# A change to a kernel

A Trainium2 kernel in Tile for eight cores. Each change is traced through the code before it is run; then its result is given, and at the end why.

## The inputs

From the reference program:

~~~python
kernel_name = 'mk_vit_tower_d1_tok_img256_r4_f80869'
~~~

The reference program's inputs, by name, type and shape, before any split over the cores:

~~~text
x: bfloat16 [16, 1, 224, 224]
L0_tok_W: bfloat16 [64, 64]
L0_tok_b: bfloat16 [64]
L0_attn_W_ih: bfloat16 [64, 64]
L0_attn_W_hh: bfloat16 [64, 64]
L0_attn_b_ih: bfloat16 [64]
L0_attn_b_hh: bfloat16 [64]
L0_ffn_gate_w: bfloat16 [64, 16]
L0_ffn_gate_b: bfloat16 [16]
L0_ffn_w1: bfloat16 [16, 64, 128]
L0_ffn_b1: bfloat16 [16, 128]
L0_ffn_w2: bfloat16 [16, 128, 64]
L0_ffn_b2: bfloat16 [16, 64]
L0_ffn_gamma: bfloat16 [64]
L0_ffn_beta: bfloat16 [64]
~~~

## The kernel

This version passes the check below. Lines that stand in the diff are not repeated here, as marked.

~~~python
from contextlib import ExitStack
import ml_dtypes
import numpy as np
import concourse.bass as bass
from concourse import mybir
F32 = mybir.dt.float32
BF16 = mybir.dt.bfloat16
F16 = mybir.dt.float16
ACTF = mybir.ActivationFunctionType
ALU = mybir.AluOpType
PSUM = bass.MemoryType.PSUM
T, E = 16, 16
CH = [(0, 4), (4, 4), (8, 4), (12, 4)]
EPS = 1e-5
def input_shard_spec():
    return {"x": (None, None, ("core_a", "core_b"), "hbm")}
def _constants():
    q = np.zeros((64, 64), np.float64)
    for m in range(63):
        q[m, : m + 1] = 1.0
        q[m, m + 1] = -(m + 1)
        q[m] /= np.sqrt((m + 1) * (m + 2))
    qt = q.T
    c = np.zeros((128, 6, 128), np.float64)
    c[:64, 0, :64] = qt
    c[:64, 0, 64:] = qt
    c[64, 0, 63] = 1.0
    c[64, 0, 127] = 1.0
    c[:, 1, :] = np.eye(128)
    for j in range(2):
        s = slice(64 * j, 64 * j + 64)
        c[64 * j : 64 * j + 63, 2, j] = 1.0 / 64
        c[64 * j : 64 * j + 64, 2, 2 + j] = 1.0 / 64
        c[s, 3, s] = qt
        c[s, 4, s] = q
        c[s, 5, :64] = np.eye(64)
        c[s, 5, 64:] = np.eye(64)
    return c.reshape(128, 768).astype(np.float16)
def _selectors():
    c = np.zeros((68, 17, 128), np.float16)
    for j in range(2):
        for e in range(17):
# ... lines 43 to 48 stand in the diff
def _body(tc, ins, outs):
# ... lines 50 to 64 stand in the diff
        ps = ctx.enter_context(tc.tile_pool(name="ps", bufs=1, space=PSUM))
        dp = ctx.enter_context(tc.tile_pool(name="dp", bufs=1, space=bass.MemoryType.DRAM))
# ... lines 67 to 73 stand in the diff
            PE.matmul(o, lhsT=lhsT, rhs=rhs, start=True, stop=True)
        xin = sb([112, 8, 112], BF16, "xin")
        identb = sb([128, 128], BF16, "identb")
        cstA = sb([128, 3, 128], F16, "cstA")
        cstB = sb([128, 3, 128], F16, "cstB")
        sel = sb([68, 17, 128], F16, "sel")
        W = sb([64, 2, 64], BF16, "W")
        Wih = sb([64, 64], BF16, "Wih")
        Whh = sb([64, 2, 64], BF16, "Whh")
        bcol = sb([65, 1], BF16, "bcol")
        bhc = sb([128, 1], BF16, "bhc")
        boc = sb([128, 1], BF16, "boc")
        gamb = sb([128, 1], BF16, "gamb")
        w1r = sb([65, 16, 128], BF16, "w1r")
        gwr = sb([64, 16], BF16, "gwr")
        gbr = sb([98, 16], BF16, "gbr")
        w2r = sb([128, 16, 64], BF16, "w2r")
        b2r = sb([128, 2, 64], BF16, "b2r")
        def two(name):
            return ins[name][:, :].unsqueeze(1).broadcast_to([64, 2, 64])
        def col(name):
            return ins[name][:].unsqueeze(1)
        dum = sb([1, 2], F32, "dum")
        nhalf = sb([98, 4], F32, "nhalf")
        WqB = sb([128, 128], F16, "WqB")
        WTB = sb([128, 128], BF16, "WTB")
        WhhB = sb([128, 128], BF16, "WhhB")
        WihB = sb([128, 128], F16, "WihB")
        gqB = sb([128, 32], F16, "gqB")
        GG = [sb([98, 2, 128], F16, f"GG{k}") for k in range(2)]
        c3 = cdram[:, :].rearrange("p (s c) -> p s c", s=6)
        SP.dma_start(out=xin[:], in_=ins["x"][:, 0].rearrange("t (i p) w -> (t i) p w", p=8))
        ACT.dma_start(out=cstA[:], in_=c3[:, 0:3])
        DVE.memset(dum[:, 0:1], 0.0)
        ACT.activation(out=dum[:, 1:2], in_=dum[:, 0:1], func=ACTF.Tanh)
        SP.dma_start(out=W[:], in_=two("L0_tok_W"))
        for t_ in (WqB, WihB, WhhB, WTB, gqB, b2r):
            DVE.memset(t_[:], 0.0)
        DVE.memset(bcol[64:65, :], 1.0)
        POOL.dma_start(out=bcol[0:64, :], in_=col("L0_tok_b"))
        SP.dma_start(out=Wih[:], in_=ins["L0_attn_W_ih"][:, :])
        SP.dma_start(out=Whh[:], in_=two("L0_attn_W_hh"))
        POOL.dma_start(out=bhc[0:64, :], in_=col("L0_attn_b_ih"))
        POOL.dma_start(out=bhc[64:128, :], in_=col("L0_attn_b_hh"))
        SP.dma_start(out=w1r[0:64], in_=ins["L0_ffn_w1"].rearrange("e h f -> h e f"))
        SP.dma_start(out=w1r[64:65], in_=ins["L0_ffn_b1"][:, :].unsqueeze(0))
        SP.dma_start(out=cstB[:], in_=c3[:, 3:6])
        SP.dma_start(out=w2r[:], in_=ins["L0_ffn_w2"].rearrange("e f h -> f e h"))
        SP.dma_start(out=gwr[:], in_=ins["L0_ffn_gate_w"][:, :])
        SP.dma_start(out=gbr[:], in_=ins["L0_ffn_gate_b"][:].unsqueeze(0).broadcast_to([98, 16]))
        SP.dma_start(out=sel[:], in_=sdram[:, :].rearrange("p (s c) -> p s c", s=17))
        SP.dma_start(out=b2r[34:50, 0, :], in_=ins["L0_ffn_b2"][:, :])
        SP.dma_start(out=b2r[51:67, 1, :], in_=ins["L0_ffn_b2"][:, :])
        for j in (0, 64):
            SP.dma_start(out=gamb[j : j + 64, :], in_=col("L0_ffn_gamma"))
        SP.dma_start(out=boc[0:64, :], in_=col("L0_ffn_beta"))
        SP.dma_start(out=boc[64:128, :], in_=col("L0_tok_b"))
        SP.dma_start(out=identb[:], in_=idram[:, :])
        POOL.memset(nhalf[:], -0.5)
        for k in range(2):
            POOL.memset(GG[k][:], 0.0)
            POOL.memset(GG[k][:, :, 50:51], 1.0)
            POOL.memset(GG[k][:, :, 67:68], 1.0)
        C1, IDH = cstA[:, 0, :], cstA[:, 1, :]
        V12, V3 = cstA[:, 2, 0:2], cstA[:, 2, 2:4]
# ... lines 139 to 198 stand in the diff
        def eps_add(v_ps, n, name):
            vs = wk.tile([98, 2 * n], F32, name=f"vs{name}", tag=f"vs{n}")
            DVE.tensor_scalar(out=vs[:], in0=v_ps, scalar1=EPS, scalar2=None, op0=ALU.add)
            return vs
        def rsqrt(vs, n, name, dt):
            rs = wk.tile([98, 2 * n], dt, name=f"rs{name}", tag=f"rs{n}{dt}")
            POOL.tensor_tensor(out=rs[:], in0=vs[:], in1=nhalf[:, 0 : 2 * n], op=ALU.pow)
            return rs
        def spread(rs, b_ps, n):
            for k in range(n):
                for j in range(2):
                    mm1(
                        b_ps[64 * j : 64 * j + 64, 98 * k : 98 * k + 98],
                        rs[:, 2 * k + j : 2 * k + j + 1].broadcast_to([98, 64]), IDH[0:98, 0:98],
                    )
        u1 = [sb([128, 196], F16, f"u1_{g}") for g in range(4)]
# ... lines 215 to 320 stand in the diff
        for c, (t0, n) in enumerate(CH):
# ... lines 322 to 396 stand in the diff
                        in0=L["th"][:].rearrange("n (k a) e -> n k a e", a=2)[:, :, a, :],
# ... lines 398 to 417 stand in the diff
                        in_=gdr[c][r0:r1, :].rearrange("e n -> (e n)").unsqueeze(0)
# ... lines 419 to 560 stand in the diff
                        (SP, ACT if t0 + n == T else SP)[tl].dma_start(
# ... lines 562 to 589 stand in the diff
~~~

## The check

Each version is built for the chip and then run in the instruction-level simulator with its race detector on. The run must end, and the outputs must be finite and agree with the reference within bounds. A version can fail by a data race, a semaphore race, a deadlock, NaN or inf, wrong values, a read of memory that it has not written, or a refusal by the build. The simulator fills memory that was never written with NaN and refuses most reads of bytes that still belong to an earlier tile. Tile gives a tile its slot at its first write; tiles of one tag take their slots in the order in which the code first writes them, while other ready work may be reordered; a deadlock over slots is found when the kernel is built.

## Change 1, to the kernel above

~~~diff
--- before.py
+++ after.py
@@ -43,6 +43,53 @@
             c[17 * j + e, e, 64 * j : 64 * j + 63] = 1.0
             c[34 + 17 * j + e, e, 64 * j + 63] = 1.0
     return c.reshape(68, 17 * 128)
+class Planner:
+    TAIL = dict(PE=0.18, ACT=0.14, DVE=0.13, POOL=0.08, SP=0.0)
+    def __init__(self):
+        self.ops = []
+        self.done = {}
+        self.slots = dict(z=4, m=2, y0=1, y1=1)
+    def ready(self, **at):
+        self.done.update(at)
+    def op(self, name, pri, eng, fn, after="", take=(), give=(), tail=None):
+        self.ops.append((pri, len(self.ops), name, eng, fn, after.split(), take, give, tail))
+    def run(self):
+        todo = sorted(self.ops, key=lambda o: o[:2])
+        free = dict.fromkeys(self.TAIL, 0.0)
+        events = []
+        now, order = 0.0, []
+        while todo:
+            for e in [e for e in events if e[0] <= now]:
+                events.remove(e)
+                for tag in e[1]:
+                    self.slots[tag] += 1
+            started = False
+            for o in todo:
+                pri, _, name, eng, fn, after, take, give, tail = o
+                if any(self.done.get(a, 1e9) > now for a in after):
+                    continue
+                if any(self.slots[t] < take.count(t) for t in take):
+                    continue
+                idle = [e for e in eng if free[e] <= now]
+                if not idle:
+                    continue
+                e = min(idle, key=lambda x: eng[x])
+                for t in take:
+                    self.slots[t] -= 1
+                free[e] = now + eng[e]
+                end = free[e] + (self.TAIL[e] if tail is None else tail)
+                self.done[name] = end
+                if give:
+                    events.append((end, give))
+                todo.remove(o)
+                order.append(o)
+                fn(e)
+                started = True
+                break
+            if not started:
+                later = [t for t in list(free.values()) + list(self.done.values()) + [e[0] for e in events] if t > now]
+                assert later, [o[2] for o in todo][:20]
+                now = min(later)
 def kernel(tc, ins, outs):
     with tc.manual_schedule():
         _body(tc, ins, outs)
@@ -50,15 +97,12 @@
     nc = tc.nc
     out = outs[0]
     PE, ACT, DVE, POOL, SP = nc.tensor, nc.scalar, nc.vector, nc.gpsimd, nc.sync
+    ENG = dict(ACT=ACT, DVE=DVE, POOL=POOL)
     cdram = nc.inline_tensor(_constants(), name="kconst")
     sdram = nc.inline_tensor(_selectors(), name="ksel")
     idram = nc.inline_tensor(np.eye(128).astype(ml_dtypes.bfloat16), name="kident")
-    plan = []
-    def at(t, fn, *a, **k):
-        plan.append((t, len(plan), lambda: fn(*a, **k)))
-    def run():
-        for _, _, fn in sorted(plan, key=lambda p: p[:2]):
-            fn()
+    plan = Planner()
+    op = plan.op
     with ExitStack() as ctx:
         pool = ctx.enter_context(tc.tile_pool(name="sb", bufs=1))
         wk = ctx.enter_context(tc.tile_pool(name="wk", bufs=2))
@@ -67,7 +111,7 @@
         def sb(shape, dt, name):
             return pool.tile(shape, dt, name=name)
         def bank(name, tag, shape=(128, 512), dt=F32):
-            return ps.tile(list(shape), dt, name=name, tag=tag, bufs=4 if tag == "z" else 1)
+            return ps.tile(list(shape), dt, name=name, tag=tag, bufs=dict(z=4, m=2).get(tag, 1))
         def mm(o, lhsT, rhs, start, stop):
             PE.matmul(o, lhsT=lhsT, rhs=rhs, start=start, stop=stop, skip_group_check=True)
         def mm1(o, lhsT, rhs):
@@ -139,60 +183,72 @@
         QTB, QB, DUP = cstB[:, 0, :], cstB[:, 1, :], cstB[:, 2, :]
         Wd = W[:].rearrange("d a k -> d (a k)")
         Whd = Whh[:].rearrange("d a k -> d (a k)")
-        def blk(dst, src, w=64, e1=DVE.tensor_copy, e2=DVE.tensor_copy):
-            e1(out=dst[0:64, 0:w], in_=src[0:64])
-            e2(out=dst[64:128, w : 2 * w], in_=src[64:128])
+        def cp(e, out, in_):
+            (ACT.copy if e == "ACT" else ENG[e].tensor_copy)(out=out, in_=in_)
+        EITHER = lambda n: dict(ACT=0.055 + n / 1200, DVE=0.066 + n / 960)
+        S = {}
+        def blk_ops(name, pri, dst, src, after, w=64, give=()):
+            for j in range(2):
+                op(
+                    f"{name}{j}", pri, EITHER(w),
+                    lambda e, j=j: cp(e, dst[64 * j : 64 * j + 64, w * j : w * j + w], src()[64 * j : 64 * j + 64]),
+                    after + (f" {name}0" if j else ""), give=give if j else (),
+                )
+        plan.ready(
+            xin=2.85, cstA=3.2, W=3.3, bcol=3.2, bhc=4.0, Wih=3.8, Whh=4.4, w1r=6.1, cstB=6.4, w2r=7.9,
+            gwr=8.0, gbr=8.1, sel=9.2, b2r=9.2, gamb=10.2, boc=11.4, identb=11.9,
+        )
         xp = sb([112, 7, 2, 8, 8], BF16, "xp")
         xT = sb([128, T, 7, 7], BF16, "xT")
         ihT = sb([64, 64], BF16, "ihT")
-        S = {}
-        def xp_copy(a, cp):
-            cp(
+        for a in range(2):
+            op(f"xp{a}", 0, dict(DVE=0.185), lambda e, a=a: DVE.tensor_copy(
                 out=xp[:, :, a],
                 in_=xin[:].rearrange("n p (j a q) -> n j a p q", a=2, q=8)[:, :, a],
-            )
-        def wq():
+            ), "xin")
+        def wq(e):
             S["wq"] = bank("wq", "y0")
             mm1(S["wq"][:, 0:64], Wd, C1[0:64, 0:64])
-            blk(WqB, S["wq"][:, 0:64])
+        op("wq", 0, dict(PE=0.054), wq, "W cstA", ["y0"])
+        blk_ops("WqB", 0, WqB, lambda: S["wq"][:, 0:64], "wq", give=["y0"])
         def transposes(h):
             j0, j1 = ((0, 4), (4, 7))[h]
-            S["xt", h] = bank(f"xt{h}", "z", (128, 4, 112))
-            for j in range(j0, j1):
-                mm1(
-                    S["xt", h][:, j - j0, :], xp[:, j].rearrange("n a p q -> n (a p q)"),
-                    IDH[0:112, 0:112],
-                )
-        def xT_copy(h, t0, t1, cp):
+            def fn(e):
+                S["xt", h] = bank(f"xt{h}", "z", (128, 4, 112))
+                for j in range(j0, j1):
+                    mm1(
+                        S["xt", h][:, j - j0, :], xp[:, j].rearrange("n a p q -> n (a p q)"),
+                        IDH[0:112, 0:112],
+                    )
+            op(f"tr{h}", 0, dict(PE=0.094 * (j1 - j0)), fn, "xp0 xp1 cstA", ["z"])
+        def xT_copy(h, t0, t1, eng, pri):
             j0, j1 = ((0, 4), (4, 7))[h]
-            src = S["xt", h][:, 0 : j1 - j0, 7 * t0 : 7 * t1]
-            cp(
-                out=xT[:, t0:t1, :, j0:j1].rearrange("k t i j -> k (t i) j"),
-                in_=src.rearrange("k j n -> k n j"),
+            op(
+                f"xT{h}{t0}", pri, {k: v for k, v in EITHER(7 * (t1 - t0) * (j1 - j0)).items() if k in eng},
+                lambda e: cp(
+                    e, xT[:, t0:t1, :, j0:j1].rearrange("k t i j -> k (t i) j"),
+                    S["xt", h][:, 0 : j1 - j0, 7 * t0 : 7 * t1].rearrange("k j n -> k n j"),
+                ),
+                f"tr{h}" + (f" xT{h}0" if t0 else ""), give=["z"] if t0 else [],
             )
-        def wih_a():
+        for h in range(2):
+            transposes(h)
+            xT_copy(h, 0, 4, ("DVE", "ACT")[h], 0)
+            xT_copy(h, 4, 16, ("DVE", "ACT")[h], 2)
+        def wi(e):
             S["wi"] = bank("wi", "y1")
             mm1(S["wi"][0:64, 0:64], Wih[:], IDH[0:64, 0:64])
-            ACT.copy(out=ihT[:], in_=S["wi"][0:64, 0:64])
-        def wih_b():
-            S["wh"] = bank("wh", "y1")
+            mm1(S["wi"][:, 64:128], Whd, IDH[0:64, 0:64])
+        def wh(e):
+            S["wh"] = bank("wh", "z")
             mm1(S["wh"][:, 0:64], C1[0:64, :], ihT[:])
-            mm1(S["wh"][:, 64:128], Whd, IDH[0:64, 0:64])
-            blk(WihB, S["wh"][:, 0:64])
-            blk(WhhB, S["wh"][:, 64:128])
+        op("wi", 3, dict(PE=0.11), wi, "Wih Whh cstA", ["y1"])
+        op("ihT", 3, EITHER(64), lambda e: cp(e, ihT[:], S["wi"][0:64, 0:64]), "wi")
+        blk_ops("WhhB", 4, WhhB, lambda: S["wi"][:, 64:128], "wi ihT", give=["y1"])
+        op("wh", 3, dict(PE=0.054), wh, "ihT", ["z"])
+        blk_ops("WihB", 3, WihB, lambda: S["wh"][:, 0:64], "wh", give=["z"])
         def xTs(t0, n):
             return xT[:, t0 : t0 + n].rearrange("k t i j -> k (t i j)")
-        at(2.81, xp_copy, 0, DVE.tensor_copy)
-        at(2.82, xp_copy, 1, DVE.tensor_copy)
-        at(2.9, wq)
-        at(3.3, transposes, 0)
-        at(3.6, transposes, 1)
-        at(3.9, xT_copy, 0, 0, 4, DVE.tensor_copy)
-        at(4.1, xT_copy, 1, 0, 4, ACT.copy)
-        at(4.15, xT_copy, 0, 4, 16, DVE.tensor_copy)
-        at(4.3, xT_copy, 1, 4, 16, ACT.copy)
-        at(4.35, wih_a)
-        at(5.5, wih_b)
         def var_mm(sq, var_w, v_ps, n):
             for k in range(n):
                 mm1(v_ps[:, 2 * k : 2 * k + 2], sq[:, 98 * k : 98 * k + 98], var_w)
@@ -215,106 +271,121 @@
         def bias_q(o, n):
             return (o, C1[0:65, :], bcol[:].broadcast_to([65, n]))
         def ln1(g):
-            def h_mm():
+            def h_mm(e):
                 S["h", g] = bank(f"h{g}", "z", (128, 196))
                 mm(*bias_q(S["h", g][:], 196), True, False)
                 mm(S["h", g][:], WqB[:], xTs(4 * g, 4), False, True)
-            def square():
-                S["sq", g] = wk.tile([128, 196], BF16, name=f"sqa{g}", tag="sq")
+            def square(e):
+                S["sq", g] = wk.tile([128, 196], BF16, name=f"sqa{g}", tag=f"sqa{g}", bufs=1)
                 ACT.activation(out=S["sq", g][:], in_=S["h", g][:], func=ACTF.Square)
-            def v1_copy():
+            def v1_copy(e):
                 S["v1", g] = wk.tile([128, 196], F32, name=f"v1_{g}", tag=f"v1_{g}", bufs=1)
-                DVE.tensor_copy(out=S["v1", g][:], in_=S["h", g][:])
-            def var():
+                cp(e, S["v1", g][:], S["h", g][:])
+            def var(e):
                 S["vb", g] = bank(f"vb{g}", "m")
                 var_mm(S["sq", g], V12, S["vb", g][0:98, 0:4], 2)
-            def eps():
+            def eps(e):
                 S["vs", g] = eps_add(S["vb", g][0:98, 0:4], 2, f"a{g}")
-            def pw():
+            def pw(e):
                 S["rs", g] = rsqrt(S["vs", g], 2, f"a{g}", F16)
-            def spr():
+            def spr(e):
                 S["sp", g] = bank(f"sp{g}", "z", (128, 196))
                 spread(S["rs", g], S["sp", g], 2)
-            def mul():
+            def mul(e):
                 DVE.tensor_tensor(out=u1[g][:], in0=S["v1", g][:], in1=S["sp", g][:], op=ALU.mult)
-            def x_part():
-                if g % 2 == 0:
-                    S["rnn", g // 2] = bank(f"rnn{g // 2}", ("r", "y0")[g // 2], (128, 8, 49))
-                    mm(
-                        S["rnn", g // 2][:].rearrange("k t n -> k (t n)"), DUP,
-                        bhc[:].broadcast_to([128, 392]), True, False,
-                    )
+            def x_bias(e):
+                S["rnn", g // 2] = bank(f"rnn{g // 2}", ("m", "y0")[g // 2], (128, 8, 49))
+                mm(
+                    S["rnn", g // 2][:].rearrange("k t n -> k (t n)"), DUP,
+                    bhc[:].broadcast_to([128, 392]), True, False,
+                )
+            def x_part(e):
                 dst = S["rnn", g // 2][:, 4 * (g % 2) : 4 * (g % 2) + 4].rearrange("k t n -> k (t n)")
                 mm(dst, WihB[:], u1[g][:], False, False)
-            at((4.43, 4.65, 5.6, 5.75)[g], h_mm)
-            at((4.78, 5.0, 5.95, 6.3)[g], square)
-            at((5.03, 6.05, 7.5, 7.85)[g], v1_copy)
-            at((5.13, 5.3, 6.3, 6.65)[g], var)
-            at((5.42, 5.6, 6.6, 7.55)[g], eps)
-            at((5.62, 6.61, 7.6, 8.6)[g], pw)
-            at((6.75, 7.72, 8.75, 9.75)[g], spr)
-            at((7.2, 8.2, 9.2, 10.2)[g], mul)
-            at((7.6, 8.6, 9.6, 10.6)[g], x_part)
-        T_R = 7.95
-        SR = 0.5
+            p = (0.5, 5, 8, 10)[g]
+            op(f"h{g}", p, dict(PE=0.33), h_mm, f"bcol WqB1 xT00 xT10" + (" xT04 xT14" if g else ""), ["z"])
+            op(f"sqa{g}", p, dict(ACT=0.214), square, f"h{g}")
+            op(f"v1{g}", p + 0.3, EITHER(196), v1_copy, f"h{g} sqa{g}", give=["z"])
+            op(f"va{g}", p, dict(PE=0.1), var, f"sqa{g}", ["m"])
+            op(f"ea{g}", p, dict(DVE=0.069), eps, f"va{g}", give=["m"])
+            op(f"pa{g}", p, dict(POOL=0.983), pw, f"ea{g}" + (f" pa{g - 1}" if g else ""))
+            op(f"sp{g}", p, dict(PE=0.33), spr, f"pa{g} cstA", ["z"])
+            op(f"u{g}", p, dict(DVE=0.273), mul, f"sp{g} v1{g}", give=["z"])
+            if g % 2 == 0:
+                op(f"xb{g // 2}", p, dict(PE=0.33), x_bias, "bhc cstB " + ("ea0" if g == 0 else "ea3"), (["m"], ["y0"])[g // 2])
+            op(f"x{g}", p, dict(PE=0.163), x_part, f"u{g} WihB1 xb{g // 2}")
         for g in range(4):
             ln1(g)
         R = [sb([128, n, 49], F16, f"R{c}") for c, (t0, n) in enumerate(CH)]
         where = [(c, t - t0) for c, (t0, n) in enumerate(CH) for t in range(t0, t0 + n)]
         def rnn_step(t):
-            dst = S["rnn", t // 8][:, t % 8, :]
+            dst = lambda: S["rnn", t // 8][:, t % 8, :]
+            def step(e):
+                c, tl = where[t - 1]
+                mm(dst(), WhhB[:], R[c][:, tl, :], False, True)
+            def tanh(e):
+                c, tl = where[t]
+                ACT.activation(out=R[c][:, tl, :], in_=dst(), func=ACTF.Tanh)
             if t:
-                c, tl = where[t - 1]
-                mm(dst, WhhB[:], R[c][:, tl, :], False, True)
-            c, tl = where[t]
-            ACT.activation(out=R[c][:, tl, :], in_=dst, func=ACTF.Tanh)
+                op(f"rm{t}", 0, dict(PE=0.041), step, f"r{t - 1} x{t // 4} WhhB1")
+            op(
+                f"r{t}", 0, dict(ACT=0.092), tanh, f"rm{t}" if t else "x0",
+                give=["m"] if t == 7 else ["y0"] if t == 15 else [],
+            )
         for t in range(T):
-            at(T_R + SR * t, rnn_step, t)
+            rnn_step(t)
         w1q = sb([128, 16, 128], F16, "w1q")
         gbf = sb([98, 4, 16], F32, "gbf")
         w2c = sb([128, 16, 64], BF16, "w2c")
+        w2s = sb([128, 16], F32, "w2s")
+        w2m = sb([128, 16], F32, "w2m")
+        b2s = sb([128, 2], F32, "b2s")
+        b2m = sb([128, 2], F32, "b2m")
         b2c = sb([128, 2, 64], F32, "b2c")
         b2h = sb([128, 128], F16, "b2h")
         gamf = sb([128, 1], F32, "gamf")
         def w1_prep(k):
-            p_ = bank(f"w1p{k}", "z")
-            mm1(p_[:], C1[0:65, :], w1r[:, 4 * k : 4 * k + 4, :].rearrange("h e f -> h (e f)"))
-            w1d = w1q[:, 4 * k : 4 * k + 4, :].rearrange("h e f -> h (e f)")
-            if k % 2:
-                DVE.tensor_scalar(out=w1d, in0=p_[:], scalar1=0.5, scalar2=None, op0=ALU.mult)
-            else:
-                ACT.mul(out=w1d, in_=p_[:], mul=0.5)
-        def gq_prep():
-            p_ = bank("gqp", "y1")
-            mm1(p_[:, 0:16], C1[0:64, :], gwr[:])
-            blk(gqB, p_[:, 0:16], 16)
-            POOL.tensor_copy(out=gbf[:], in_=gbr[:].unsqueeze(1).broadcast_to([98, 4, 16]))
-        def center(dst, src, n, name):
-            s_ = sb([128, n], F32, f"cs{name}")
-            DVE.reduce_sum(out=s_[:], in_=src, axis=mybir.AxisListType.X)
-            POOL.tensor_scalar(out=s_[:], in0=s_[:], scalar1=1.0 / 64, scalar2=None, op0=ALU.mult)
-            POOL.tensor_tensor(
-                out=dst, in0=src, in1=s_[:].unsqueeze(2).broadcast_to([128, n, 64]), op=ALU.subtract
-            )
-        def w2_prep():
-            center(w2c[:], w2r[:], 16, "w2")
-        def b2_prep():
-            center(b2c[:], b2r[:], 2, "b2")
-            POOL.tensor_scalar(
-                out=b2h[:], in0=b2c[:].rearrange("k a h -> k (a h)"), scalar1=0.5, scalar2=None,
-                op0=ALU.mult,
-            )
-            POOL.tensor_copy(out=gamf[:], in_=gamb[:])
-        def wt_prep():
-            p_ = bank("wtp", "z")
-            mm1(p_[:, 0:64], Wd, IDH[0:64, 0:64])
-            blk(WTB, p_[:, 0:64])
+            def m_(e):
+                S["w1", k] = bank(f"w1p{k}", "z")
+                mm1(S["w1", k][:], C1[0:65, :], w1r[:, 4 * k : 4 * k + 4, :].rearrange("h e f -> h (e f)"))
+            def c_(e):
+                w1d = w1q[:, 4 * k : 4 * k + 4, :].rearrange("h e f -> h (e f)")
+                if e == "DVE":
+                    DVE.tensor_scalar(out=w1d, in0=S["w1", k][:], scalar1=0.5, scalar2=None, op0=ALU.mult)
+                else:
+                    ACT.mul(out=w1d, in_=S["w1", k][:], mul=0.5)
+            op(f"w1m{k}", 12 + 0.5 * k, dict(PE=0.43), m_, "w1r", ["z"])
+            op(f"w1q{k}", 12 + 0.5 * k, EITHER(512), c_, f"w1m{k}", give=["z"])
         for k in range(4):
-            at((5.95, 6.4, 7.1, 8.1)[k], w1_prep, k)
-        at(8.7, gq_prep)
-        at(11.05, w2_prep)
-        at(13.65, b2_prep)
-        at(14.55, wt_prep)
+            w1_prep(k)
+        def gqm(e):
+            S["gq"] = bank("gqp", "z")
+            mm1(S["gq"][:, 0:16], C1[0:64, :], gwr[:])
+        op("gqm", 9, dict(PE=0.03), gqm, "gwr", ["z"])
+        blk_ops("gqB", 9, gqB, lambda: S["gq"][:, 0:16], "gqm", 16, give=["z"])
+        op("gbf", 9, dict(POOL=0.18), lambda e: POOL.tensor_copy(
+            out=gbf[:], in_=gbr[:].unsqueeze(1).broadcast_to([98, 4, 16])), "gbr")
+        def center(dst, src, s_, m_, a, b, name, pri, after):
+            n = b - a
+            op(f"{name}a", pri, dict(DVE=0.07 + n * 0.067), lambda e: DVE.reduce_sum(
+                out=s_[:, a:b], in_=src[:, a:b], axis=mybir.AxisListType.X), after)
+            op(f"{name}b", pri, dict(POOL=0.2), lambda e: POOL.tensor_scalar(
+                out=m_[:, a:b], in0=s_[:, a:b], scalar1=1.0 / 64, scalar2=None, op0=ALU.mult), f"{name}a")
+            op(f"{name}c", pri, dict(POOL=0.1 + n * 0.115), lambda e: POOL.tensor_tensor(
+                out=dst[:, a:b], in0=src[:, a:b],
+                in1=m_[:, a:b].unsqueeze(2).broadcast_to([128, n, 64]), op=ALU.subtract), f"{name}b")
+        for k in range(4):
+            center(w2c, w2r, w2s, w2m, 4 * k, 4 * k + 4, f"w2{k}", 14 + 0.3 * k, "w2r")
+        center(b2c, b2r, b2s, b2m, 0, 2, "b2", 17, "b2r")
+        op("b2h", 17, dict(POOL=0.49), lambda e: POOL.tensor_scalar(
+            out=b2h[:], in0=b2c[:].rearrange("k a h -> k (a h)"), scalar1=0.5, scalar2=None, op0=ALU.mult),
+            "b2c")
+        op("gamf", 18, dict(POOL=0.12), lambda e: POOL.tensor_copy(out=gamf[:], in_=gamb[:]), "gamb")
+        def wtm(e):
+            S["wt"] = bank("wtp", "z")
+            mm1(S["wt"][:, 0:64], Wd, IDH[0:64, 0:64])
+        op("wtm", 17, dict(PE=0.054), wtm, "r7", ["z"])
+        blk_ops("WTB", 17, WTB, lambda: S["wt"][:, 0:64], "wtm", give=["z"])
         v16 = [sb([128, 49 * n], F16, f"v16_{c}") for c, (t0, n) in enumerate(CH)]
         gT = [sb([128, 49 * n], F16, f"gT{c}") for c, (t0, n) in enumerate(CH)]
         gB, gdr = {}, {}
@@ -322,75 +393,75 @@
             if c:
                 gB[c] = sb([128, 17, 49 * n], F16, f"gB{c}")
                 gdr[c] = dp.tile([68, 49 * n], F16, name=f"gdr{c}")
-        def gate(c, t):
+        def gate(c, p):
             t0, n = CH[c]
             cw, nk = 49 * n, n // 2
             G = 2 * nk
             L = {}
-            EW = DVE if c < 2 else POOL
             gg = GG[c % 2]
             sc = gg[:, 0:nk, 0:34].rearrange("n k (a e) -> n k a e", a=2)
             gp = gg[:, 0:nk, 34:68].rearrange("n k (a e) -> n k a e", a=2)
-            def q_mm():
-                L["q"] = bank(f"q{c}", "y1" if c == 1 else "m")
+            def q_mm(e):
+                L["q"] = bank(f"q{c}", "m")
                 L["qp"], L["vp"] = L["q"][:, 0:cw], L["q"][0:98, 200 : 200 + G]
                 mm(*bias_q(L["qp"], cw), True, False)
                 mm(L["qp"], WqB[:], xTs(t0, n), False, False)
                 mm(L["qp"], QTB, R[c][:].rearrange("k t n -> k (t n)"), False, True)
-            def v_copy():
-                DVE.tensor_copy(out=v16[c][:], in_=L["qp"])
-            def square():
+            def v_copy(e):
+                cp(e, v16[c][:], L["qp"])
+            def square(e):
                 L["sq"] = wk.tile([128, cw], BF16, name=f"sqb{c}", tag="sqb")
-                EW.tensor_tensor(out=L["sq"][:], in0=v16[c][:], in1=v16[c][:], op=ALU.mult)
-            def var():
+                ENG[e].tensor_tensor(out=L["sq"][:], in0=v16[c][:], in1=v16[c][:], op=ALU.mult)
+            def logits(e):
                 for k in range(nk):
                     mm1(
                         L["q"][0:98, 256 + 32 * k : 288 + 32 * k], v16[c][:, 98 * k : 98 * k + 98],
                         gqB[:],
                     )
+            def var(e):
                 var_mm(L["sq"], V12, L["vp"], nk)
-            def eps():
+            def eps(e):
                 L["vs"] = eps_add(L["vp"], nk, f"b{c}")
-            def pw():
+            def pw(e):
                 L["rs"] = rsqrt(L["vs"], nk, f"b{c}", F32)
                 L["rs4"] = L["rs"][:].rearrange("n (k a) -> n k a", k=nk)
-            def rs_col():
+            def rs_col(e):
                 POOL.tensor_copy(out=sc[:, :, :, 16], in_=L["rs4"])
-            def scale():
+            def scale(e):
                 L["lr"] = wk.tile([98, G, 16], F32, name=f"lr{c}", tag="lr")
                 DVE.tensor_tensor(
                     out=L["lr"][:],
                     in0=L["q"][0:98, 256 : 256 + 16 * G].rearrange("n (g e) -> n g e", g=G),
                     in1=L["rs"][:].unsqueeze(2).broadcast_to([98, G, 16]), op=ALU.mult,
                 )
-            def bias():
+            def bias(e):
                 L["lg"] = wk.tile([98, G, 16], F32, name=f"lg{c}", tag="lg")
-                EW.tensor_tensor(out=L["lg"][:], in0=L["lr"][:], in1=gbf[:, 0:G], op=ALU.add)
-            def top():
+                ENG[e].tensor_tensor(out=L["lg"][:], in0=L["lr"][:], in1=gbf[:, 0:G], op=ALU.add)
+            def top(e):
                 L["mx"] = wk.tile([98, G, 8], F32, name=f"mx{c}", tag="mx")
                 for k in range(G):
                     DVE.max(out=L["mx"][:, k, :], in_=L["lg"][:, k, :])
-            def mean():
+            def mean(e):
                 L["sm"] = wk.tile([98, G], F32, name=f"sm{c}", tag="sm")
-                EW.tensor_tensor(
+                ENG[e].tensor_tensor(
                     out=L["sm"][:], in0=L["mx"][:, :, 0], in1=L["mx"][:, :, 1], op=ALU.add
                 )
-            def mask():
+            def mask(e):
                 L["mk"] = wk.tile([98, G, 16], F32, name=f"mk{c}", tag="mk")
                 DVE.tensor_tensor(
                     out=L["mk"][:], in0=L["lg"][:],
                     in1=L["mx"][:, :, 1:2].broadcast_to([98, G, 16]), op=ALU.is_ge,
                 )
-            def diff():
+            def diff(e):
                 L["dl"] = wk.tile([98, G, 16], F32, name=f"dl{c}", tag="dl")
                 DVE.scalar_tensor_tensor(
                     out=L["dl"][:], in0=L["sm"][:].unsqueeze(2).broadcast_to([98, G, 16]),
                     scalar=-0.5, in1=L["lg"][:], op0=ALU.mult, op1=ALU.add,
                 )
-            def tanh():
+            def tanh(e):
                 L["th"] = wk.tile([98, G, 16], F32, name=f"th{c}", tag="th")
                 ACT.activation(out=L["th"][:], in_=L["dl"][:], func=ACTF.Tanh)
-            def plain():
+            def plain(e):
                 for a in range(2):
                     DVE.scalar_tensor_tensor(
                         out=gp[:, :, a, 0:16],
@@ -398,20 +469,20 @@
                         scalar=1.0, in1=L["mk"][:].rearrange("n (k a) e -> n k a e", a=2)[:, :, a, :],
                         op0=ALU.add, op1=ALU.mult,
                     )
-            def scaled():
-                EW.tensor_tensor(
+            def scaled(e):
+                ENG[e].tensor_tensor(
                     out=sc[:, :, :, 0:16], in0=gp[:, :, :, 0:16],
                     in1=L["rs4"].unsqueeze(3).broadcast_to([98, nk, 2, 16]), op=ALU.mult,
                 )
-            def trans():
-                L["t"] = bank(f"t{c}", "r" if c in (1, 2) else "m", (128, cw))
+            def trans(e):
+                L["t"] = bank(f"t{c}", "m", (128, cw))
                 for k in range(nk):
                     mm1(L["t"][:, 98 * k : 98 * k + 98], gg[:, k, :], IDH[0:98, 0:98])
-            def g_copy():
-                ACT.copy(out=gT[c][:], in_=L["t"][:])
-            def put():
+            def g_copy(e):
+                cp(e, gT[c][:], L["t"][:])
+            def put(e):
                 SP.dma_start(out=gdr[c][:], in_=gT[c][0:68, :])
-            def get(j):
+            def get(e, j):
                 for r0, r1, d0, d1 in ((17 * j, 17 * j + 17, 0, 63), (34 + 17 * j, 51 + 17 * j, 63, 64)):
                     SP.dma_start(
                         out=gB[c][64 * j + d0 : 64 * j + d1].rearrange("p e n -> p (e n)"),
@@ -419,142 +490,169 @@
                         .broadcast_to([d1 - d0, 17 * cw]),
                     )
             slow = 1.0 if c < 2 else 1.15
-            for dt, fn in (
-                (0.23, q_mm), (0.58, v_copy), (0.95, square), (1.28, var), (1.55, eps), (1.75, pw),
-                (2.84, rs_col), (2.83, scale), (3.08, bias), (3.35, top), (3.83, mean), (3.9, mask),
-                (4.04, diff), (4.3, tanh), (4.58, plain), (4.92, scaled), (5.18, trans), (5.52, g_copy),
-            ):
-                at(t + dt * slow, fn)
+            DP = (lambda d, pl: dict(DVE=d)) if c == 0 else (lambda d, pl: dict(POOL=pl))
+            f = n / 4
+            N = lambda s: f"{s}{c}"
+            last = t0 + n - 1
+            op(N("q"), p, dict(PE=0.5 * f), q_mm, f"r{last} cstB bcol WqB1", ["m"])
+            op(N("v"), p, dict(DVE=0.066 + 0.2 * f) if c == 0 else EITHER(cw), v_copy, N("q"))
+            op(N("s"), p, DP(0.171, 0.51), square, N("v"))
+            op(N("l"), p, dict(PE=0.06), logits, N("v") + " gqB1")
+            op(N("va_"), p, dict(PE=0.1), var, N("s") + " " + N("l"))
+            op(N("e"), p, dict(DVE=0.069), eps, N("va_"))
+            op(N("p"), p, dict(POOL=0.34 + 0.64 * f), pw, N("e"))
+            op(N("rc"), p + 0.1, dict(POOL=0.126), rs_col, N("p") + (f" tt{c - 2}" if c > 1 else ""))
+            op(N("sc"), p, dict(DVE=0.135), scale, N("p"), give=["m"])
+            op(N("bi"), p, DP(0.135, 0.275), bias, N("sc") + " gbf")
+            op(N("tp"), p, dict(DVE=0.085 * G), top, N("bi"))
+            op(N("mn"), p, DP(0.073, 0.154), mean, N("tp"))
+            op(N("mk"), p + 0.05, dict(DVE=0.135), mask, N("tp"))
+            op(N("df"), p, dict(DVE=0.135), diff, N("mn"))
+            op(N("th"), p, dict(ACT=0.147), tanh, N("df"))
+            op(N("pl"), p, dict(DVE=0.204), plain, N("th") + " " + N("mk") + (f" tt{c - 2}" if c > 1 else ""))
+            op(N("sd"), p, DP(0.135, 0.25), scaled, N("pl"))
+            op(N("tt"), p, dict(PE=0.17), trans, N("sd") + " " + N("rc"), ["m"])
+            op(N("gT"), p, EITHER(cw), g_copy, N("tt"), give=["m"])
             if c:
-                at(t + 5.9 * slow, put)
-                at(t + 5.9 * slow + 2.0, get, 0)
-                at(t + 5.9 * slow + 2.05, get, 1)
-        def moe(c, t, P, tx):
+                op(N("put"), p, dict(SP=0.57), put, N("gT"), tail=1.5)
+                op(N("get0"), p, dict(SP=1.2), lambda e: get(e, 0), N("put"), tail=2.9)
+                op(N("get1"), p, dict(SP=1.2), lambda e: get(e, 1), N("put") + " " + N("get0"), tail=2.9)
+        def moe(c, p0, P):
             t0, n = CH[c]
             cw = 49 * n
             ge = 392 // cw
             NG = 16 // ge
             L = {}
-            def xs_alloc():
+            def xs_alloc(e):
                 L["xs"] = wk.tile([128, 17, cw], F16, name=f"xs{c}", tag=f"xs{n}")
-            def xs_psum(e0, ne):
-                b_ = bank(f"gb{c}_{e0}", "z", (128, ge, cw))
-                for e in range(ne):
-                    mm1(b_[:, e], sel[:, e0 + e, :], gT[c][0:68, :])
+            def spread_gates(e, e0, ne):
+                L["gb", e0] = bank(f"gb{c}_{e0}", "z", (128, ge, cw))
+                for i in range(ne):
+                    mm1(L["gb", e0][:, i], sel[:, e0 + i, :], gT[c][0:68, :])
+            def xs_psum(e, e0, ne):
+                b_ = L["gb", e0]
                 DVE.tensor_tensor(
                     out=L["xs"][:, e0 : e0 + ne, :],
                     in0=v16[c][:].unsqueeze(1).broadcast_to([128, ne, cw]), in1=b_[:, 0:ne], op=ALU.mult,
                 )
-            def xs_sbuf(e0, ne):
+            def xs_sbuf(e, e0, ne):
                 DVE.tensor_tensor(
                     out=L["xs"][:, e0 : e0 + ne, :],
                     in0=v16[c][:].unsqueeze(1).broadcast_to([128, ne, cw]),
                     in1=gB[c][:, e0 : e0 + ne, :], op=ALU.mult,
                 )
-            def first(p):
-                if p == 0:
-                    L["y"] = [bank(f"y{c}_{r}", f"y{r}", (128, cw)) for r in range(2)]
+            def first(e, p):
                 L["z", p] = [bank(f"z{c}_{p}_{j}", "z", (128, ge, cw)) for j in range(2)]
                 for el in range(ge):
-                    e = ge * p + el
+                    x = ge * p + el
                     for j in range(2):
                         for f in range(2):
                             mm(
                                 L["z", p][j][64 * f : 64 * f + 64, el],
-                                w1q[64 * j : 64 * j + 64, e, 64 * f : 64 * f + 64],
-                                L["xs"][64 * j : 64 * j + 64, e, :], True, True,
+                                w1q[64 * j : 64 * j + 64, x, 64 * f : 64 * f + 64],
+                                L["xs"][64 * j : 64 * j + 64, x, :], True, True,
                             )
-            def evac(p, j):
+            def evac(e, p, j):
                 h_ = wk.tile([128, ge * cw], BF16, name=f"h{c}_{p}_{j}", tag="h", bufs=8)
                 L["h", p, j] = h_
                 hd = h_[:].rearrange("f (e n) -> f e n", e=ge)
-                if c and j == 1 and p % 2 == 1:
+                if e == "DVE":
                     DVE.tensor_relu(out=hd, in_=L["z", p][j][:])
                 else:
                     ACT.activation(out=hd, in_=L["z", p][j][:], func=ACTF.Relu)
-            def second(p):
+            def second(e, p):
+                if p == 0:
+                    L["y"] = [bank(f"y{c}_{r}", f"y{r}", (128, cw)) for r in range(2)]
                 for el in range(ge):
-                    e = ge * p + el
+                    x = ge * p + el
                     for j in range(2):
                         for r in range(2):
                             mm(
                                 L["y"][r][64 * j : 64 * j + 64, :],
-                                w2c[64 * r : 64 * r + 64, e, :],
+                                w2c[64 * r : 64 * r + 64, x, :],
                                 L["h", p, j][64 * r : 64 * r + 64, el * cw : (el + 1) * cw],
-                                e == 0, e == 15 and r == 1,
+                                x == 0, x == 15 and r == 1,
                             )
-            def rest():
+            def rest(e):
                 mm(L["y"][0][:], b2h[:], gT[c][:], False, False)
                 mm(L["y"][0][:], QB, L["xs"][:, 16, :], False, True)
+            N = lambda s, *a: f"{s}{c}" + "".join(f"_{x}" for x in a)
+            sem = 392 / 1200
+            for p in range(NG):
+                ne = ge if p < NG - 1 or c == 0 else ge + 1
+                pr = p0 + p * P
+                if c == 0:
+                    op(N("gb", p), pr - 1.0, dict(PE=sem), lambda e, p=p: spread_gates(e, ge * p, ge), N("gT") + " sel", ["z"])
+                    op(N("xs", p), pr - 1.0, dict(DVE=0.477), lambda e, p=p: (xs_alloc(e) if p == 0 else None, xs_psum(e, ge * p, ge)), N("gb", p), give=["z"])
+                else:
+                    op(N("xs", p), pr - 1.5, dict(DVE=0.07 + 0.102 * ne * n / 4), lambda e, p=p, ne=ne: (xs_alloc(e) if p == 0 else None, xs_sbuf(e, ge * p, ne)),
+                       N("get0") + " " + N("get1") + " " + N("v") + (f" rest{c - 2}" if c > 1 else ""))
+                op(N("f", p), pr, dict(PE=sem), lambda e, p=p: first(e, p), N("xs", p) + f" w1q{(ge * p) // 4}" + (" " + N("f", p - 1) if p else ""), ["z", "z"])
+                for j in range(2):
+                    op(N("h", p, j), pr + 0.3, EITHER(392), lambda e, p=p, j=j: evac(e, p, j), N("f", p), give=["z"])
+                op(N("s_", p), pr + 1.0, dict(PE=sem), lambda e, p=p: second(e, p),
+                   N("h", p, 0) + " " + N("h", p, 1) + f" w2{(ge * p) // 4}c" + (" " + N("s_", p - 1) if p else ""), ["y0", "y1"] if p == 0 else [])
+            pe = p0 + NG * P
             if c == 0:
-                at(tx, xs_alloc)
-                for p in range(NG):
-                    at(tx + max(0, p - 1) * P, xs_psum, ge * p, ge)
-                at(tx + NG * P, xs_psum, 16, 1)
-            else:
-                at(tx, xs_alloc)
-                for p in range(NG):
-                    ne = ge if p < NG - 1 else ge + 1
-                    at(tx + (p + 0.5) * P, xs_sbuf, ge * p, ne)
-            for p in range(NG):
-                at(t + p * P, first, p)
-                at(t + p * P + 0.4, evac, p, 0)
-                at(t + p * P + 0.41, evac, p, 1)
-                at(t + (p + 2) * P + 0.05, second, p)
-            at(t + (NG + 1) * P + 0.1, rest)
+                op(N("gb", "u"), pe - 1.0, dict(PE=sem / 2), lambda e: spread_gates(e, 16, 1), N("gT") + " sel", ["z"])
+                op(N("xs", "u"), pe - 1.0, dict(DVE=0.27), lambda e: xs_psum(e, 16, 1), N("gb", "u") + " " + N("xs", 0), give=["z"])
+            op(N("rest"), pe + 1.0, dict(PE=0.33), rest, N("s_", NG - 1) + " b2h " + (N("xs", "u") if c == 0 else N("xs", NG - 1)))
             return L
         mine = [sb([98, n // 2, 128], BF16, f"mine{c}") for c, (t0, n) in enumerate(CH)]
         recv = [[sb([14, 8, 896], BF16, f"recv{c}_{k}") for k in range(n // 2)] for c, (t0, n) in enumerate(CH)]
-        def finish(c, t, M, cc):
+        def finish(c, p, M, cc):
             t0, n = CH[c]
             cw, nk = 49 * n, n // 2
             L = {}
-            def res():
-                L["b"] = bank(f"ob{c}", "r")
+            def res(e):
+                L["b"] = bank(f"ob{c}", "m")
                 L["hr"], L["vp"] = L["b"][:, 256 : 256 + cw], L["b"][0:98, 200 : 200 + 2 * nk]
                 mm(L["hr"], DUP, boc[:].broadcast_to([128, cw]), True, False)
                 mm(L["hr"], WTB[:], xTs(t0, n), False, False)
                 mm(L["hr"], IDH, R[c][:].rearrange("k t n -> k (t n)"), False, True)
-            def half():
+            def half(e):
                 L["y1"] = wk.tile([128, cw], F32, name=f"y1_{c}", tag="y1")
-                ACT.copy(out=L["y1"][:], in_=M["y"][1][:])
-            def total():
+                cp(e, L["y1"][:], M["y"][1][:])
+            def total(e):
                 L["yy"] = wk.tile([128, cw], F32, name=f"yy{c}", tag="yy")
                 DVE.tensor_tensor(out=L["yy"][:], in0=L["y1"][:], in1=M["y"][0][:], op=ALU.add)
-            def square():
+            def square(e):
                 L["sq"] = wk.tile([128, cw], BF16, name=f"sqc{c}", tag="sqc")
-                ACT.activation(out=L["sq"][:], in_=L["yy"][:], func=ACTF.Square)
-            def var():
+                if e == "ACT":
+                    ACT.activation(out=L["sq"][:], in_=L["yy"][:], func=ACTF.Square)
+                else:
+                    DVE.tensor_tensor(out=L["sq"][:], in0=L["yy"][:], in1=L["yy"][:], op=ALU.mult)
+            def var(e):
                 var_mm(L["sq"], V3, L["vp"], nk)
-            def eps():
+            def eps(e):
                 L["vs"] = eps_add(L["vp"], nk, f"c{c}")
-            def pw():
+            def pw(e):
                 L["rs"] = rsqrt(L["vs"], nk, f"c{c}", F16)
-            def spr():
+            def spr(e):
                 spread(L["rs"], L["b"][:, 0:cw], nk)
-            def norm():
+            def norm(e):
                 L["t1"] = wk.tile([128, cw], F32, name=f"t1{c}", tag="t1")
                 DVE.scalar_tensor_tensor(
                     out=L["t1"][:], in0=L["yy"][:], scalar=gamf[:, 0:1], in1=L["b"][:, 0:cw],
                     op0=ALU.mult, op1=ALU.mult,
                 )
-            def add():
+            def add(e):
                 L["o"] = wk.tile([128, cw], BF16, name=f"o{c}", tag="o")
                 DVE.tensor_tensor(out=L["o"][:], in0=L["t1"][:], in1=L["hr"], op=ALU.add)
-            def trans():
-                L["op"] = bank(f"op{c}", "r", (98, nk, 128), BF16)
+            def trans(e):
+                L["op"] = bank(f"op{c}", "m", (98, nk, 128), BF16)
                 for k in range(nk):
                     PE.transpose(L["op"][:, k, :], L["o"][:, 98 * k : 98 * k + 98], identb[:])
-            def m_copy():
-                ACT.copy(out=mine[c][:], in_=L["op"][:])
-            def send():
+            def m_copy(e):
+                cp(e, mine[c][:], L["op"][:])
+            def send(e):
                 L["inc"] = 0
                 for k in range(nk):
                     L["inc"] += cc.remote_dma_broadcast_einops(
                         recv[c][k][:], mine[c][:, k, :], remote_sem=cc.sems[c],
                         repeat="R (p j) f -> S p R (j f)", sizes={"j": 7},
                     )
-            def store():
+            def store(e):
                 cc.wait_inc(cc.sems[c], L["inc"], acquire=[r[:] for r in recv[c]])
                 for k in range(nk):
                     for tl in range(2):
@@ -562,28 +660,33 @@
                             out=out[t0 + 2 * k + tl].rearrange("(a i b j) d -> i a (b j d)", a=4, i=7, b=2),
                             in_=recv[c][k][7 * tl : 7 * tl + 7].rearrange("i (a b) f -> i a (b f)", a=4),
                         )
-            slow = 1.0 if t0 + n == T else 1.2
-            for dt, fn in (
-                (-0.2, res), (0.0, half), (0.36, total), (0.78, square), (1.2, var), (1.45, eps),
-                (1.65, pw), (2.75, spr), (3.15, norm), (3.6, add), (4.05, trans), (4.4, m_copy),
-                (4.8, send), (7.2, store),
-            ):
-                at(t + dt * slow, fn)
+            N = lambda s: f"{s}{c}"
+            f = n / 4
+            last = t0 + n - 1
+            near = f"s_{c}_{16 // (392 // cw) - 2}"
+            op(N("res"), p - 0.5, dict(PE=0.5 * f), res, f"r{last} boc cstB WTB1 {near}", ["m"])
+            op(N("hf"), p, EITHER(cw), half, N("rest"), give=["y1"])
+            op(N("to"), p, dict(DVE=0.273), total, N("hf"), give=["y0"])
+            op(N("sq"), p, dict(ACT=0.257, DVE=0.28), square, N("to"))
+            op(N("vc"), p, dict(PE=0.1), var, N("sq") + " " + N("res"))
+            op(N("ec"), p, dict(DVE=0.069), eps, N("vc"))
+            op(N("pc"), p, dict(POOL=0.34 + 0.64 * f), pw, N("ec"))
+            op(N("spr"), p, dict(PE=0.33 * f), spr, N("pc"))
+            op(N("no"), p, dict(DVE=0.333), norm, N("spr") + " gamf")
+            op(N("ad"), p, dict(DVE=0.273), add, N("no"), give=["m"])
+            op(N("to_"), p, dict(PE=0.15), trans, N("ad") + " identb", ["m"])
+            op(N("mc"), p, EITHER(256 * f), m_copy, N("to_"), give=["m"])
+            op(N("send"), p, dict(POOL=0.2), send, N("mc"), tail=3.5)
+            op(N("st"), p, dict(SP=0.57 * n / (2 if last == T - 1 else 1)), store, N("send"))
         with tc.collective(
             replica_groups=[list(range(8))], shared_outs=[r[:] for rc in recv for r in rc], sems=len(CH)
         ) as cc:
-            tm = T_R + 3 * SR + 6.9
+            P = 0.75
+            tm = 16.5
             for c, (t0, n) in enumerate(CH):
-                P = 0.86 if c == 0 else 0.75
-                tg = (T_R + 3 * SR, T_R + 7 * SR + 0.6, 15.2, 20.6)[c]
-                gate(c, tg)
                 NG = 16 // (392 // (49 * n))
-                tx = tm - 0.9
-                if c:
-                    got = tg + 5.9 * (1.0 if c < 2 else 1.15) + 5.3
-                    tm = max(got + 0.6, tm)
-                    tx = max(tm - 0.75 * NG * P, got)
-                M = moe(c, tm, P, tx)
-                finish(c, tm + (NG + 2.3) * P, M, cc)
+                gate(c, (4, 13, 18, 24)[c])
+                M = moe(c, tm, P)
                 tm += NG * P
-            run()
+                finish(c, 0 if c == len(CH) - 1 else tm + 4, M, cc)
+            plan.run()
~~~

### Trace

1. Diff hunks, in order.
   - `Planner` replaces hand-set times: it fixes emission order from estimated times, with `slots = dict(z=4, m=2, y0=1, y1=1)`.
   - `bank` gets `bufs=dict(z=4, m=2).get(tag, 1)`; tag `r` disappears.
   - Setup: `cp`, `blk_ops`, `xp`, `wq`, transposes, `wi`/`wh`. `Whd` now goes into the `wi` bank.
   - `ln1`: square tags become `sqa{g}`, bufs 1. `x_bias` is split from `x_part`; rnn banks are `m` and `y0`.
   - Weight preparation: w2 is centred in four slices, with separate sum and mean tiles.
   - `gate`, `moe`, `finish`: dependency strings, `take` and `give` lists. `y0`/`y1` are first written in `second`.
   - The driver sets `tm = 16.5`, `P = 0.75`, then `plan.run()`.

2. PSUM total: 4 z + 2 m + y0 + y1 = 8 banks. Every tile has at most 2 KiB per partition: 512 fp32 in `w1p`, 392 in `z`, 452 columns reached in `ob`. The Trainium skill's PSUM page gives eight 2 KiB banks, so the banks fit exactly.

3. Is every `give` on the last reader?
   - `wq` is released by `WqB1`, which waits for `WqB0`.
   - `wi` is read by `ihT`, `WhhB0` and `WhhB1`; `"wi ihT"` makes the last one final.
   - `xt{h}` is released by `xT{h}4`, after `xT{h}0`.
   - `h{g}` is released by `v1{g}`, whose string is `f"h{g} sqa{g}"`.
   - Bank `q{c}` is read by `v`, `e` and `sc`; `sc` follows `p`, `e`, `va_`, and `va_` follows `s` and `l`.
   - `ob{c}` is released by `ad`, behind `no`, `spr`, `pc`, `ec`.
   - `y1` goes at `hf`, `y0` at `to`; both follow `rest`.
   No reader comes after its release.

4. Can the planner's own `assert later` fire through hold-and-wait? A `z` holder needs only a copy, relu or multiply to release, never another bank. An `m` holder `q` reaches `sc` without another `m`. rnn 0 holds one `m` until `r7`, and `x1` needs `va1`, which uses the other `m` and returns it at `ea1`. `s_{c}_0` takes `y0` and `y1` together. No bank cycle exists in the plan.

5. Accumulation bits. The skill says that a `first_mm` clears bits over the bank and the written quadrants. In `rnn`, `x_bias` starts all 392 columns once; `x_part` and `step` use start False, and nothing else starts there. In `q{c}` the three matmuls of `qp` are emitted in one function, before `logits` and `var`, which start afresh. In `ob`, `hr` is complete inside `res` before `vc` or `spr`. In `y`, `x == 0` starts the two 64-partition halves separately, which are different quadrants. The sums survive.

6. Are producers always emitted first?
   - `f_p` uses experts 2p and 2p+1 and names `w1q{(2p)//4}`; p=0 gives 0, p=3 gives 1, p=7 gives 3.
   - `second` names `w2{...}c` with the same arithmetic.
   - `rest` names `xs{c}_7`, which for c≥1 has `ne = ge + 1` and so writes row 16; for c=0 it names `xs0_u`.
   - `xs_alloc` runs at p=0. For c=0 `gb0_0` has the lowest priority number and goes first; for c≥1 all eight become ready together and `xs_0` sorts first.
   - `scaled` and `plain` reuse `GG[c % 2]` and wait for `tt{c-2}`; `rc` does too.
   - `xs{c}` waits for `rest{c-2}`, the last reader of its slot.
   These closures are explicit.

7. Operands. POOL variants in `square`, `bias`, `mean`, `scaled` and `center` touch SBUF only, which the skill requires because GpSimd cannot access PSUM. `cp` is given ACT or DVE wherever the source is PSUM. `k in eng` with `eng="DVE"` selects exactly one key. DVE in `moe` reads one PSUM tensor at a time; `total` reads SBUF `y1` and PSUM `y0`. All are legal.

8. SBUF tags the planner does not model: `vs2`, `rs2`, `h`. `vs2` has two slots. On the estimates `pa1` is emitted before `ea3`, since `va3` waits for an `m`. Even if that order flipped, `ea3` on DVE would wait for `pa1` on POOL, which needs only `ea1` and `pa0`. This cannot become a cycle.

9. `rs2` float32: `p3` reuses the slot of `p1`, still read by `sd1`, both on POOL. From `p1` to `sd1` the plan needs about 1.06+0.27+0.36+0.47+0.23+0.27+0.29+0.33 = 3.3 us. `p3` follows `r15`, eight steps after `r7` at 0.453 each, so at least 3.6 us later, plus lower priority 24 against 13. The order holds by estimate, not by a dependency.

10. Tag `h`, eight slots, is two evacuations per p, so `h{c}_4` reuses what `s_{c}_0` reads. `s_{c}_0` waits for `y0`/`y1` from `to{c-1}` and `hf{c-1}`. Their priority for c=2 is 32.5, while `h2_4` has 31.8. Could an evacuation be queued on DVE ahead of `to1`, and hang?
    - Take `f1_7` ending at 0 with `xs2` already done: `s_1_6` 0.13, `f2_0` 0.46, `s_1_7` 0.79, `f2_1` 1.12, `rest1` 1.45, done 1.96.
    - `hf1` finds ACT idle at 2.01. `to1` is ready at 2.37; DVE holds `h2_2` and `h2_3` until 3.23, then takes `to1`. `f2_4` waits for banks until 2.88, so `h2_4` is ready at 3.39.
    - `s_2_0` follows near 3.69, after `f2_5`, which needs only `h2_3`'s banks.
    So the order is safe, by about 0.16 us. Four z banks throttle `f` to roughly one trip per 0.55 us, which leaves the gaps.

11. Does other DVE work break that margin? `xs2` (priorities 27 to 32.25) would delay `to1`, but until `xs2_p` is emitted `f2_p` cannot run either. For c=1, `get1` ends about 10 us after `gT1`, since `get1` waits for `get0`, so moe 1 starts after `hf0`. For c=0, `y0` is freed at `r15` well before `h0_4`. The exact landing of `get12` cannot be fixed on paper.

12. SP and the exchange: `st` follows `send` with a 3.5 us tail; each chunk has its own `cc.sems[c]`, and `send` depends on no later SP work. No cross-core cycle appears.

13. Weighing. Races are covered by emission order and Tile's own waits; banks, accumulation and operands close. The riskiest new access is the `h{c}_4` tile with only eight slots, held by the z-bank throttle (`take ["z", "z"]`) by estimate alone. If it breaks, the result would be a slot deadlock. The forecast is a narrow pass.

Verdict before the run: it passes the check (chance of passing: 57 in 100).

### Result

The version deadlocked.

~~~text
concourse.bass_interp.DeadlockException: Deadlock detected!
Tile h2_4_0_1103 (needed by I-1104, InstActivation from kernel.py::562) is waiting for a slot of tag 'h' of pool 'wk' (bufs=8); all of that tag's slots are held by h2_0_0_1025, h2_0_1_1027, h2_1_0_1052, h2_1_1_1064, h2_2_0_1069, h2_2_1_1081, h2_3_0_1083, h2_3_1_1085.
Tile z2_6_0_1121 (needed by I-1123, InstMatmult from kernel.py::116) is waiting for a slot of tag 'z' of pool 'ps' (bufs=4); all of that tag's slots are held by z2_4_0_1087, z2_4_1_1088, z2_5_0_1105, z2_5_1_1106.
If the tiles on a line above must be live at the same time, raise bufs= for their tag or give some of them another tag.
Core 0, ins I-1116, InstTensorScalarPtr from kernel.py::560 deadlocked waiting for instruction I-1104, InstActivation from kernel.py::562 to start in instruction I-1116
Core 0, ins I-1118, InstActivation from kernel.py::562 deadlocked waiting for instruction I-1116, InstTensorScalarPtr from kernel.py::560 to start in instruction I-1118
Core 0, ins I-1118, InstActivation from kernel.py::562 deadlocked waiting for instruction I-1104, InstActivation from kernel.py::562 to start in instruction I-1118
Core 0, ins I-1120, InstTensorTensor from kernel.py::618 deadlocked waiting for instruction I-1116, InstTensorScalarPtr from kernel.py::560 to start in instruction I-1120
Core 0, ins I-1124, InstMatmult from kernel.py::116 deadlocked waiting for instruction I-1123, InstMatmult from kernel.py::116 to start in instruction I-1124
Core 0, ins I-1125, InstMatmult from kernel.py::116 deadlocked waiting for instruction I-1124, InstMatmult from kernel.py::116 to start in instruction I-1125
Core 0, ins I-1127, InstMatmult from kernel.py::116 deadlocked waiting for instruction 
~~~

## Trying a fix

Step 10 asked for this order and cleared it by an estimate that did not hold. `h2_4_0`, I-1104, needs one of eight `h` slots, all held by `h2_0` to `h2_3`. The first are read by `s_2_0`, which needs `y0`, freed by `to1`. On DVE the relu I-1116 waits for I-1104, and the InstTensorTensor at 618, I-1120, evidently `total` of chunk 1, waits behind I-1116. `z2_6_0` with its four held banks is a consequence; the message is cut after I-1127. The change set it off: `self.slots` has no `h`, and `h2_4` has priority 31.8 against 32.5 for `to1`. A repair can count these slots or add a dependency, so that no evacuation is emitted before the reader that frees its slot; a few more buffers would only move the estimate. Step 9's `p3` against `sd1` is the same slip and gets a dependency.

~~~diff
--- before.py
+++ after.py
@@ -49,5 +49,5 @@
         self.ops = []
         self.done = {}
-        self.slots = dict(z=4, m=2, y0=1, y1=1)
+        self.slots = dict(z=4, m=2, y0=1, y1=1, h=8)
     def ready(self, **at):
         self.done.update(at)
@@ -501,5 +501,5 @@
             op(N("va_"), p, dict(PE=0.1), var, N("s") + " " + N("l"))
             op(N("e"), p, dict(DVE=0.069), eps, N("va_"))
-            op(N("p"), p, dict(POOL=0.34 + 0.64 * f), pw, N("e"))
+            op(N("p"), p, dict(POOL=0.34 + 0.64 * f), pw, N("e") + (f" sd{c - 2} rc{c - 2}" if c > 1 else ""))
             op(N("rc"), p + 0.1, dict(POOL=0.126), rs_col, N("p") + (f" tt{c - 2}" if c > 1 else ""))
             op(N("sc"), p, dict(DVE=0.135), scale, N("p"), give=["m"])
@@ -590,7 +590,7 @@
                 op(N("f", p), pr, dict(PE=sem), lambda e, p=p: first(e, p), N("xs", p) + f" w1q{(ge * p) // 4}" + (" " + N("f", p - 1) if p else ""), ["z", "z"])
                 for j in range(2):
-                    op(N("h", p, j), pr + 0.3, EITHER(392), lambda e, p=p, j=j: evac(e, p, j), N("f", p), give=["z"])
+                    op(N("h", p, j), pr + 0.3, EITHER(392), lambda e, p=p, j=j: evac(e, p, j), N("f", p), ["h"], ["z"])
                 op(N("s_", p), pr + 1.0, dict(PE=sem), lambda e, p=p: second(e, p),
-                   N("h", p, 0) + " " + N("h", p, 1) + f" w2{(ge * p) // 4}c" + (" " + N("s_", p - 1) if p else ""), ["y0", "y1"] if p == 0 else [])
+                   N("h", p, 0) + " " + N("h", p, 1) + f" w2{(ge * p) // 4}c" + (" " + N("s_", p - 1) if p else ""), ["y0", "y1"] if p == 0 else [], ["h", "h"])
             pe = p0 + NG * P
             if c == 0:
~~~

With `h=8` counted, `h2_4_0` is emitted only after `s_2_0`, hence after `to1`, so its slot wait points backwards. The new risk is hold-and-wait in the plan: `f2_4` and `f2_5` may keep all four `z` banks meanwhile, but `s_2_0`, `rest1`, `hf1` and `to1` take none. `sd` and `rc` of chunk c-2 need no new bank. PSUM and SBUF totals stay. Slots of other `wk` tags, such as `vs2`, remain uncounted, and the message was cut, so a later fault may show. Chance of passing: 83 in 100.

The patched version passed the check.

The run confirms that this patch set ends the deadlock; the patched version was not run on a chip. It cures the fault: the planner now counts `h`, so `h2_4_0` follows `s_2_0`, and the eight slots stay. It gives up the planner's freedom to place an evacuation ahead of that release. The `sd`/`rc` hunk was not tested alone, so its need is not proven. All the other tags of pool `wk`, `vs2` and `rs2` among them, remain uncounted.

## Why change 1 failed

The deciding rules are Tile's: a tile gets its slot at its first write, and tiles of one tag are first written in the order of the code. Under `tc.manual_schedule()`, where each engine issues its instructions in the order written, a wait for a slot can therefore end only if the reader that frees it can run without anything queued behind the waiting write. Here the DVE relu had to keep its turn behind the ACT one, and `total` stood behind that relu.

That it was chunk 1's `total` follows from the holders: all eight slots already belonged to chunk 2, so chunk 1's last `second` trips had run, and they came after chunk 0's `total`. The link through `y0` is read from the code, since the printed lines do not name that tag.

In the earlier passing kernel `bufs=8` also stood. There hand-set times put `total` of chunk 1 at most about 2.16 after chunk 2's start, ahead of chunk 2's trip-4 `evac` at 3.4.

On a chip. The build stops while the instructions are being ordered, so no program exists and nothing reaches a chip.

The trace in hindsight. Step 10 found the cycle, apart from placing the blocked evacuation itself on DVE, and then closed it with "So the order is safe, by about 0.16 us". Its arithmetic holds only with `xs2` already done and no other work on DVE or ACT. No line of the code fixes that.

Step 11 excused the gap with "until `xs2_p` is emitted `f2_p` cannot run either". That is true for each p, but it does not protect the order. `xs2_6` (31.5) and `xs2_7` (32.25) both outrank `to1` on DVE and gate neither `f2_4` nor `h2_4`; the first costs 0.274 and the second 0.376, each more than the margin. Which work delayed DVE in the failing build is not named by the message.

Step 4 checked hold-and-wait over the planner's four tags, although step 8 noted that `h` is not modelled. Step 8's list of unmodelled SBUF tags was itself too short: the planner counted no tag of pool `wk`, so `sqb`, `lr` and `yy`, for example, belonged on it too. Its sentence that a `z` holder needs "never another bank" holds for the plan but not for the built kernel: the relu that empties the bank needs an `h` slot, and that slot waits for a `second` that needs `y0` and `y1`. The patched version puts that wait into the plan. Step 13 named the right place and still forecast a pass.

To carry over. When a change lets a cost-estimating planner choose the emission order, check every tag with limited slots that the planner does not count. Where, under a fixed issue order, a waiting reuse would hold up work that the slot's last reader needs, and the tag is not given enough slots to remove that wait, have that reader emitted first, and let a dependency or a counted slot ensure it rather than a margin of estimated time.
